# A change to a kernel

A Trainium2 kernel in raw Bass. Each change is traced through the code before it is run; then its result is given, and at the end why.

## The inputs

From the reference program:

~~~python
kernel_name = 'mk_sandwich_d1_jaxref_r8_3863aa'
_drawn_inputs = setup_inputs
def setup_inputs(seed: int=0):
    np.random.seed(seed)
    _w = jnp.asarray
    def _L0_attn_setup():
        import jax, jax.numpy as jnp
        import numpy as np
        D_MODEL = 128
        N_HEADS = 16
        D_HEAD = 64
        BATCH = 4
        SEQ = 256
        NEG = -1000000000.0
        key = jax.random.key(seed)
        k1, k2, k3, k4, k5 = jax.random.split(key, 5)
        x = jax.random.normal(k1, (BATCH, SEQ, D_MODEL), dtype=jnp.float32)
        std = 0.02
        wq = jax.random.normal(k2, (N_HEADS, D_HEAD, D_MODEL), dtype=jnp.float32) * std
        wk = jax.random.normal(k3, (N_HEADS, D_HEAD, D_MODEL), dtype=jnp.float32) * std
        wv = jax.random.normal(k4, (N_HEADS, D_HEAD, D_MODEL), dtype=jnp.float32) * std
        wo = jax.random.normal(k5, (D_MODEL, N_HEADS * D_HEAD), dtype=jnp.float32) * std
        return {'x': x, 'wq': wq, 'wk': wk, 'wv': wv, 'wo': wo}
    _L0_attn_in = _L0_attn_setup()
    def _L0_ffn_setup():
        import jax, jax.numpy as jnp
        import numpy as np
        DIM = 128
        HIDDEN = 384
        SCALE = 1.0 / 127.0
        def _dequant(w_int, dtype):
            return w_int.astype(dtype) * jnp.asarray(SCALE, dtype)
        key = jax.random.key(seed)
        k_x, k_g, k_u, k_d = jax.random.split(key, 4)
        x = jax.random.normal(k_x, (4, 256, DIM), dtype=jnp.float32)
        w_gate = jax.random.randint(k_g, (HIDDEN, DIM), -127, 128, dtype=jnp.int32)
        w_up = jax.random.randint(k_u, (HIDDEN, DIM), -127, 128, dtype=jnp.int32)
        w_down = jax.random.randint(k_d, (DIM, HIDDEN), -127, 128, dtype=jnp.int32)
        return {'x': x, 'w_gate': w_gate, 'w_up': w_up, 'w_down': w_down}
    _L0_ffn_in = _L0_ffn_setup()
    _d = {'L0_attn_x': _L0_attn_in['x'], 'L0_attn_wq': _L0_attn_in['wq'], 'L0_attn_wk': _L0_attn_in['wk'], 'L0_attn_wv': _L0_attn_in['wv'], 'L0_attn_wo': _L0_attn_in['wo'], 'L0_ffn_w_gate': _L0_ffn_in['w_gate'], 'L0_ffn_w_up': _L0_ffn_in['w_up'], 'L0_ffn_w_down': _L0_ffn_in['w_down']}
    _x0 = _d['L0_attn_x']
    _d['L0_attn_x'] = jax.random.normal(jax.random.fold_in(jax.random.key(seed), 1), (4, 1024, 128), dtype=_x0.dtype)
    del _x0
    return _d
def setup_inputs(seed=0):
    import zlib
    import numpy as np
    out = dict(_drawn_inputs(seed))
    spreads = {}
    factors = {}
    for name, (base, spread) in spreads.items():
        noise = np.random.default_rng([zlib.crc32(name.encode()), seed]).standard_normal(out[name].shape)
        drawn = base * np.exp(spread * noise) if base else spread * noise
        out[name] = jnp.asarray(drawn.astype(out[name].dtype))
    for name, factor in factors.items():
        out[name] = (out[name] * factor).astype(out[name].dtype)
    return out
~~~

## The kernel

This version passes the check below.

~~~python
import numpy as np
import concourse.bass as bass
import concourse.mybir as mybir
from concourse.alu_op_type import AluOpType as ALU
from contextlib import ExitStack
F32 = mybir.dt.float32
F16 = mybir.dt.float16
BF16 = mybir.dt.bfloat16
I32 = mybir.dt.int32
ACT = mybir.ActivationFunctionType
AX_X = mybir.AxisListType.X
P = 128
SEQS, SEQ, DIM = 4, 1024, 128
HEADS, HEAD = 16, 64
HID = 384
PAIRS = HEADS // 2
BLOCKS = SEQ // P
CH = 512
HB = HID // P
EPS = 1e-5
W_SCALE = 64.0
Q_EVAC = 1.0 / (W_SCALE * 8)
K_EVAC = 1.0 / W_SCALE
ATT_EPS = EPS * (W_SCALE * W_SCALE) ** 2
FFN_DIV = 127.0
def step_groups(i):
    blocks = [(h, t) for h in range(2) for t in range(i + 1)]
    return [blocks[c:c + 4] for c in range(0, len(blocks), 4)]
STEPS = 2 * BLOCKS
GROUPS = [(s, blk) for s in range(STEPS) for blk in step_groups(s % BLOCKS)]
NG = len(GROUPS)
STEP_GROUPS = [[g for g in range(NG) if GROUPS[g][0] == s] for s in range(STEPS)]
POOL_GROUPS = [g for g in range(NG) if g % 4 == 2]
LAG = 1
BODY_TASKS = [
    ("q", 0, 0), None, ("k", 0, 0), ("q", 0, 1), ("k", 0, 1), ("o", 0, 0), ("v", 0, 0), ("v", 0, 1),
    ("q", 1, 0), ("o", 0, 1), ("k", 1, 0), ("q", 1, 1), ("k", 1, 1), ("o", 1, 0), ("v", 1, 0), ("v", 1, 1),
    ("o", 1, 1),
]
TASK_NO = {t: n for n, t in enumerate([t for t in BODY_TASKS if t])}
BODY_TASK_COUNT = len(TASK_NO)
W_TASKS = 8 + 3
X_TASKS = SEQS * SEQ // CH
FIRST_TASKS = (("q", 0), ("k", 0), ("q", 1), ("k", 1), ("v", 0), ("v", 1))
PRE_TASKS = W_TASKS + X_TASKS + len(FIRST_TASKS)
STACK_DMAS = 12
FFN_TASKS = 2
def build(nc, x, wq, wk, wv, wo, wg, wu, wd, out):
    ctx = ExitStack()
    def sb(name, shape, dt):
        return ctx.enter_context(nc.sbuf_tensor(name, shape, dt))
    def pb(name, shape, dt):
        return ctx.enter_context(nc.psum_tensor(name, shape, dt))
    def sem(name):
        return ctx.enter_context(nc.semaphore(name))
    with ctx:
        x_sb = sb("x_sb", [P, SEQS * BLOCKS, DIM], F32)
        xT_hi = sb("xT_hi", [P, SEQS * SEQ], F16)
        xT_lo = sb("xT_lo", [P, SEQS * SEQ], F16)
        f_int = sb("f_int", [P, 3, HB * P], I32)
        wT_hi = sb("wT_hi", [P, 4, PAIRS * P], F16)
        wT_lo = sb("wT_lo", [P, 4, PAIRS * P], F16)
        fT = sb("fT", [P, 3, HB * P], F16)
        ident = sb("ident", [P, P], F32)
        ident_bf = sb("ident_bf", [P, P], BF16)
        causal = sb("causal", [P, P], BF16)
        zeros = sb("zeros", [P, CH], F16)
        minus_half = sb("minus_half", [P, 8], F32)
        q_hi = sb("q_hi", [P, SEQ], F16)
        q_lo = sb("q_lo", [P, SEQ], F16)
        k_hi = sb("k_hi", [P, SEQ], F16)
        k_lo = sb("k_lo", [P, SEQ], F16)
        q_st = sb("q_st", [P, 2, 2, SEQ], F16)
        kh_st = sb("kh_st", [P, 2, 2, SEQ], F16)
        kl_st = sb("kl_st", [P, 2, 2, SEQ], F16)
        v_hi = sb("v_hi", [P, 2, SEQ], F16)
        v_lo = sb("v_lo", [P, 2, SEQ], F16)
        probs = sb("probs", [P, 2, 2, SEQ], F32)
        negmax = sb("negmax", [P, 4, 2], F32)
        rowsum = sb("rowsum", [P, 4, 2], F32)
        recip = sb("recip", [P, 4, 2], F32)
        pT_hi = sb("pT_hi", [P, 4, CH], F16)
        pT_lo = sb("pT_lo", [P, 4, CH], F16)
        pT_f = sb("pT_f", [P, 2, CH], F32)
        o_n = sb("o_n", [P, BLOCKS, P], F32)
        stage = sb("stage", [P, 2, CH], F32)
        oT_hi = sb("oT_hi", [P, PAIRS * SEQ], F16)
        oT_lo = sb("oT_lo", [P, PAIRS * SEQ], F16)
        w_raw = oT_hi[:, :].bitcast(F32).rearrange("p (w r d) -> p w r d", w=4, r=PAIRS)
        f_raw = oT_lo[:, 0:2 * 3 * HB * P].bitcast(F32).rearrange("p (w c) -> p w c", w=3)
        bst = sb("bst", [P, 8, 6], F32)
        mv = sb("mv", [P, 8, 2], F32)
        veps = sb("veps", [P, 8], F32)
        rstd = sb("rstd", [P, 8], F32)
        yn = sb("yn", [P, 8, DIM], F32)
        x1 = sb("x1", [P, 8, DIM], F32)
        x1n = sb("x1n", [P, 8, DIM], F32)
        x1T_hi = sb("x1T_hi", [P, SEQ], F16)
        x1T_lo = sb("x1T_lo", [P, SEQ], F16)
        t_f = sb("t_f", [P, 2, CH], F32)
        g_f = sb("g_f", [P, 2, CH], F32)
        h_f = sb("h_f", [P, 2, CH], F32)
        h_hi = sb("h_hi", [P, 2, HB, CH], F16)
        h_lo = sb("h_lo", [P, 2, HB, CH], F16)
        scores = pb("scores", [P, 2, SEQ], F32)
        pT = pb("pT", [P, 2, CH], F32)
        o_ps = pb("o_ps", [P, CH], F32)
        misc = pb("misc", [P, CH], F32)
        dma_w = sem("dma_w")
        dma_f = sem("dma_f")
        dma_x = [sem(f"dma_x{i}") for i in range(4)]
        dma_out = sem("dma_out")
        stacked = [sem("stacked0"), sem("stacked1")]
        const_made = sem("const_made")
        const_ready = sem("const_ready")
        f_cast = sem("f_cast")
        ln_x_stats = sem("ln_x_stats")
        ln_x_aggr = sem("ln_x_aggr")
        ln_x_veps = sem("ln_x_veps")
        ln_x_rstd = sem("ln_x_rstd")
        ln_x_done = sem("ln_x_done")
        bank_filled = sem("bank_filled")
        staged = sem("staged")
        hi_split = sem("hi_split")
        split_done = sem("split_done")
        scores_ready = sem("scores_ready")
        max_ready = sem("max_ready")
        probs_ready = sem("probs_ready")
        pT_filled = sem("pT_filled")
        pT_copied = sem("pT_copied")
        lo_by_vector = sem("lo_by_vector")
        lo_by_pool = sem("lo_by_pool")
        pv_done = sem("pv_done")
        recip_ready = sem("recip_ready")
        o_ready = sem("o_ready")
        y_ready = sem("y_ready")
        st1, ag1, ve1, rs1, yn1_done, x1_done = [sem(n) for n in ("st1", "ag1", "ve1", "rs1", "yn1_done", "x1_done")]
        st2, ag2, ve2, rs2, x1n_done = [sem(n) for n in ("st2", "ag2", "ve2", "rs2", "x1n_done")]
        st3, ag3, ve3, rs3, yn3_done, res_done = [sem(n) for n in ("st3", "ag3", "ve3", "rs3", "yn3_done", "res_done")]
        gu_ready, t_ready, g_ready, h_ready, hh_ready, hl_ready, z_ready = [sem(n) for n in (
            "gu_ready", "t_ready", "g_ready", "h_ready", "hh_ready", "hl_ready", "z_ready")]
        held = sem("held")
        RING = 4
        def task_count(n, seq, t):
            return n * BODY_TASK_COUNT + seq * FFN_TASKS + (PRE_TASKS + t + 1)
        pool_before = [len([q for q in POOL_GROUPS if q < g]) for g in range(NG + 1)]
        vec_before = [g - pool_before[g] for g in range(NG + 1)]
        def hi_count(n, seq, pools, tasks):
            return n * (len(POOL_GROUPS) + BODY_TASK_COUNT) + seq * FFN_TASKS + (PRE_HI + pools + tasks)
        PRE_HI = PRE_TASKS - 3
        def group_lo_ready(eng, n, g, before=0):
            if g < 0:
                g += NG
                if g in POOL_GROUPS:
                    eng.wait_ge(lo_by_pool, n * len(POOL_GROUPS) + (pool_before[g + 1] - len(POOL_GROUPS)) + 2)
                else:
                    eng.wait_ge(lo_by_vector, n * (NG - len(POOL_GROUPS)) + (vec_before[g + 1] - vec_before[NG]) + 2)
            elif g in POOL_GROUPS:
                eng.wait_ge(lo_by_pool, n * len(POOL_GROUPS) + pool_before[g + 1] + 2)
            else:
                eng.wait_ge(lo_by_vector, n * (NG - len(POOL_GROUPS)) + vec_before[g + 1] + 2)
        def hold(eng, semaphore, count):
            eng.wait_ge(semaphore, count)
            eng.sem_inc(held, 1)
        block = ctx.enter_context(nc.Block())
        @block.sync
        def _(sp):
            xv = x.rearrange("b (k p) d -> p (b k) d", p=P)
            for i in range(4):
                sp.dma_start(x_sb[:, i * 8:(i + 1) * 8, :], xv[:, i * 8:(i + 1) * 8, :]).then_inc(dma_x[i], 16)
                if i == 0:
                    for w, src in enumerate((wq, wk, wv)):
                        sp.dma_start(w_raw[:, w, :, :],
                                     src.rearrange("(r a) e d -> (a e) r d", a=2)).then_inc(dma_w, 16)
                    sp.dma_start(w_raw[:, 3, :, :], wo.rearrange("d (r c) -> d r c", c=P)).then_inc(dma_w, 16)
                    sp.dma_start(f_int[:, 0, :].rearrange("p (r d) -> p r d", d=DIM),
                                 wg.rearrange("(r p) d -> p r d", p=P)).then_inc(dma_f, 16)
                    sp.dma_start(f_int[:, 1, :].rearrange("p (r d) -> p r d", d=DIM),
                                 wu.rearrange("(r p) d -> p r d", p=P)).then_inc(dma_f, 16)
                    sp.dma_start(f_int[:, 2, :], wd).then_inc(dma_f, 16)
            def stack(buf, q_done, k_done):
                sp.wait_ge(split_done, q_done)
                for h in range(2):
                    rows = slice(h * HEAD, (h + 1) * HEAD)
                    sp.dma_start(q_st[0:HEAD, buf, h, :], q_hi[rows, :]).then_inc(stacked[buf], 16)
                    sp.dma_start(q_st[HEAD:P, buf, h, :], q_lo[rows, :]).then_inc(stacked[buf], 16)
                sp.wait_ge(split_done, k_done)
                for h in range(2):
                    rows = slice(h * HEAD, (h + 1) * HEAD)
                    for dst, src in ((kh_st, k_hi), (kl_st, k_lo)):
                        sp.dma_start(dst[0:HEAD, buf, h, :], src[rows, :]).then_inc(stacked[buf], 16)
                        sp.dma_start(dst[HEAD:P, buf, h, :], src[rows, :]).then_inc(stacked[buf], 16)
            stack(0, PRE_TASKS - 3, PRE_TASKS - 2)
            with sp.Fori(0, SEQS) as seq:
                with sp.Fori(0, SEQS) as j:
                    n = sp.snap(seq * 4 + j)
                    for u in range(2):
                        hold(sp, scores_ready, n * 2 * STEPS + (2 * BLOCKS * u + 1))
                        stack(1 - u, task_count(n, seq, TASK_NO[("q", u, 1)]), task_count(n, seq, TASK_NO[("k", u, 1)]))
                sp.wait_ge(res_done, seq * 2 + 2)
                sp.dma_start(out[bass.ds(seq, 1), :, :].rearrange("b (k p) d -> p (b k) d", p=P),
                             x_sb[:, bass.ds(seq * BLOCKS, BLOCKS), :]).then_inc(dma_out, 16)
            sp.wait_ge(dma_out, 16 * SEQS)
        @block.tensor
        def _(pe):
            mm = nc.tensor.matmul
            def task(count, before, fill):
                if before is not None:
                    pe.wait_ge(staged, before)
                fill().then_inc(bank_filled, 1)
            def transposes(srcs):
                def fill():
                    for c, s in enumerate(srcs):
                        last = nc.tensor.transpose(misc[:, c * P:(c + 1) * P], s, ident[:, :])
                    return last
                return fill
            def proj(kind, pair, seq, half):
                col = pair * P
                def fill():
                    if kind != "v":
                        w = "qk".index(kind)
                        rhs = (xT_hi[:, bass.ds(seq * SEQ + half * CH, CH)], xT_lo[:, bass.ds(seq * SEQ + half * CH, CH)])
                        lhs = (wT_hi[:, w, bass.ds(col, P)], wT_lo[:, w, bass.ds(col, P)])
                        mm(misc[:, :], lhs[0], rhs[0], start=True, stop=False)
                        mm(misc[:, :], lhs[0], rhs[1], start=False, stop=False)
                        return mm(misc[:, :], lhs[1], rhs[0], start=False, stop=True)
                    for c in range(4):
                        o = misc[:, c * P:(c + 1) * P]
                        tok = bass.ds(seq * SEQ + half * CH + c * P, P)
                        mm(o, xT_hi[:, tok], wT_hi[:, 2, bass.ds(col, P)], start=True, stop=False)
                        mm(o, xT_hi[:, tok], wT_lo[:, 2, bass.ds(col, P)], start=False, stop=False)
                        last = mm(o, xT_lo[:, tok], wT_hi[:, 2, bass.ds(col, P)], start=False, stop=True)
                    return last
                return fill
            def step_scores(s, h):
                buf, i = (s // BLOCKS) % 2, s % BLOCKS
                keys = (i + 1) * P
                q = q_st[:, buf, h, i * P:(i + 1) * P]
                for c0 in range(0, keys, CH):
                    c1 = min(c0 + CH, keys)
                    o = scores[:, h, c0:c1]
                    mm(o, q, kh_st[:, buf, h, c0:c1], start=True, stop=False)
                    mm(o, q, kl_st[:, buf, h, c0:c1], start=False, stop=(c1 < keys))
                mm(scores[:, h, i * P:keys], ident_bf[:, :], causal[:, :], start=False,
                   stop=True).then_inc(scores_ready, 1)
            done = 0
            pe.wait_ge(const_ready, 1)
            pe.wait_ge(dma_w, 64)
            for w in range(4):
                for half in range(2):
                    task(None, done if done else None, transposes(
                        [w_raw[:, w, half * 4 + c, :] for c in range(4)]))
                    done += 1
            pe.wait_ge(f_cast, 3)
            for f in range(3):
                task(None, done, transposes([f_raw[:, f, c * P:(c + 1) * P] for c in range(HB)]))
                done += 1
            for g in range(X_TASKS):
                pe.wait_ge(ln_x_done, g + 1)
                task(None, done, transposes([x1n[:, (g % 2) * 4 + c, :] for c in range(4)]))
                done += 1
            pe.wait_ge(split_done, W_TASKS + X_TASKS)
            for kind, half in FIRST_TASKS:
                task(None, done, proj(kind, 0, 0, half))
                done += 1
            pe.wait_ge(stacked[0], 16 * STACK_DMAS)
            step_scores(0, 0)
            step_scores(0, 1)
            pe.sem_inc(pv_done, RING)
            pe.sem_inc(lo_by_vector, 2)
            pe.sem_inc(lo_by_pool, 2)
            pe.sem_inc(pT_copied, 2)
            pe.sem_inc(o_ready, 1)
            pe.sem_inc(pT_filled, 1)
            pe.sem_inc(y_ready, 1)
            with pe.Fori(0, SEQS) as seq:
                with pe.Fori(0, SEQS) as j:
                    n = pe.snap(seq * 4 + j)
                    task_no = 0
                    def pv(g):
                        s, blocks = GROUPS[g]
                        buf, i = (s // BLOCKS) % 2, s % BLOCKS
                        group_lo_ready(pe, n, g)
                        if g == STEP_GROUPS[s][0]:
                            pe.wait_ge(o_ready, n * STEPS + (s + 1))
                        for c, (h, t) in enumerate(blocks):
                            o = o_ps[:, h * HEAD:(h + 1) * HEAD]
                            col = slice(c * P, (c + 1) * P)
                            vs = slice(t * P + h * HEAD, t * P + (h + 1) * HEAD)
                            mm(o, pT_hi[:, g % RING, col], v_hi[:, buf, vs], start=(t == 0), stop=False)
                            mm(o, pT_hi[:, g % RING, col], v_lo[:, buf, vs], start=False, stop=False)
                            last = mm(o, pT_lo[:, g % RING, col], v_hi[:, buf, vs], start=False, stop=(t == i))
                        last.then_inc(pv_done, 1)
                    for s in range(STEPS):
                        u, i = s // BLOCKS, s % BLOCKS
                        nxt = s + 1
                        if nxt % BLOCKS == 0:
                            pe.wait_ge(stacked[1 - u], n * 16 * STACK_DMAS + (u + 1) * 16 * STACK_DMAS)
                        pe.wait_ge(probs_ready, n * 2 * STEPS + (2 * s + 1))
                        step_scores(nxt, 0)
                        t = BODY_TASKS[s]
                        if t:
                            kind, uu, half = t
                            if kind == "o":
                                pe.wait_ge(o_ready, n * STEPS + (uu * BLOCKS + half * 4 + 4 + 1))
                                fill = transposes([o_n[:, half * 4 + c, :] for c in range(4)])
                            else:
                                gp = n * 2 + (u + 1)
                                fill = proj(kind, gp % PAIRS, (gp // PAIRS) % SEQS, half)
                            task(None, task_count(n, seq, task_no - 1), fill)
                            task_no += 1
                        if i in (0, 4):
                            pe.wait_ge(split_done, task_count(n, seq, TASK_NO[("v", 0, i // 4)] if u else i // 4 - 2))
                        for g in STEP_GROUPS[s]:
                            pe.wait_ge(probs_ready, n * 2 * STEPS + (2 * s + 1 + GROUPS[g][1][-1][0]))
                            prev = g - 2
                            if (prev % NG) in POOL_GROUPS:
                                pe.wait_ge(pT_copied, n * NG + (prev + 1 + 2))
                            else:
                                group_lo_ready(pe, n, prev)
                            for c, (h, t) in enumerate(GROUPS[g][1]):
                                last = nc.tensor.transpose(pT[:, g % 2, c * P:(c + 1) * P],
                                                           probs[:, s % 2, h, t * P:(t + 1) * P], ident[:, :])
                            last.then_inc(pT_filled, 1)
                            if g >= LAG:
                                pv(g - LAG)
                            if g == STEP_GROUPS[s][0]:
                                pe.wait_ge(probs_ready, n * 2 * STEPS + (2 * s + 2))
                                step_scores(nxt, 1)
                    for g in range(NG - LAG, NG):
                        pv(g)
                    pe.wait_ge(o_ready, n * STEPS + (STEPS + 1))
                    task(None, task_count(n, seq, task_no - 1), transposes([o_n[:, 4 + c, :] for c in range(4)]))
                    task_no += 1
                    assert task_no == BODY_TASK_COUNT
                nb = pe.snap(seq * 4 + 4)
                pe.wait_ge(split_done, nb * BODY_TASK_COUNT + seq * FFN_TASKS + PRE_TASKS)
                pe.wait_ge(probs_ready, nb * 2 * STEPS + 2)
                for half in range(2):
                    for c in range(4):
                        tok = half * CH + c * P
                        o = scores[:, 0, half * CH + c * P:half * CH + (c + 1) * P]
                        for r in range(PAIRS):
                            w = slice(r * P, (r + 1) * P)
                            a = slice(r * SEQ + tok, r * SEQ + tok + P)
                            mm(o, oT_hi[:, a], wT_hi[:, 3, w], start=(r == 0), stop=False)
                            mm(o, oT_hi[:, a], wT_lo[:, 3, w], start=False, stop=False)
                            last = mm(o, oT_lo[:, a], wT_hi[:, 3, w], start=False, stop=(r == PAIRS - 1))
                    last.then_inc(y_ready, 1)
                for half in range(2):
                    pe.wait_ge(x1n_done, seq * 2 + half + 1)
                    task(None, nb * BODY_TASK_COUNT + seq * FFN_TASKS + (PRE_TASKS + half),
                         transposes([x1n[:, half * 4 + c, :] for c in range(4)]))
                for c in range(2 * HB):
                    half, hb = c // HB, c % HB
                    bank = 1 - c % 2
                    if hb == 0:
                        pe.wait_ge(split_done, nb * BODY_TASK_COUNT + seq * FFN_TASKS + (PRE_TASKS + half + 1))
                    if c >= 2:
                        pe.wait_ge(h_ready, seq * 2 * HB + c - 1)
                    elif c == 1:
                        pe.wait_ge(yn1_done, seq * 2 + 2)
                    for m in range(2):
                        o = scores[:, bank, m * CH:(m + 1) * CH]
                        w = fT[:, m, hb * P:(hb + 1) * P]
                        mm(o, w, x1T_hi[:, half * CH:(half + 1) * CH], start=True, stop=False)
                        last = mm(o, w, x1T_lo[:, half * CH:(half + 1) * CH], start=False, stop=True)
                    last.then_inc(gu_ready, 1)
                for half in range(2):
                    pe.wait_ge(hl_ready, seq * 2 * HB + (half + 1) * HB)
                    for c in range(4):
                        o = pT[:, half, c * P:(c + 1) * P]
                        col = slice(c * P, (c + 1) * P)
                        for hb in range(HB):
                            w = fT[:, 2, hb * P:(hb + 1) * P]
                            mm(o, h_hi[:, half, hb, col], w, start=(hb == 0), stop=False)
                            last = mm(o, h_lo[:, half, hb, col], w, start=False, stop=(hb == HB - 1))
                    last.then_inc(z_ready, 1)
                pe.wait_ge(yn3_done, seq * 2 + 2)
        @block.scalar
        def _(act):
            def copy_task(count_filled, slot, cols, scale, free):
                act.wait_ge(bank_filled, count_filled)
                if free is not None:
                    act.wait_ge(split_done, free)
                nc.scalar.activation(stage[:, slot, 0:cols], misc[:, 0:cols], ACT.Copy, scale=scale).then_inc(staged, 1)
            def task_copy(n, seq, t, kind):
                scale = {"q": Q_EVAC, "k": K_EVAC, "v": 1.0, "o": 1.0}[kind]
                copy_task(task_count(n, seq, t), (PRE_TASKS + t) % 2, CH, scale, task_count(n, seq, t - 2))
            def exp(n, s, first=False):
                def head(h):
                    i = s % BLOCKS
                    keys = (i + 1) * P
                    if first:
                        act.wait_ge(max_ready, h + 1)
                    else:
                        act.wait_ge(max_ready, n * 2 * STEPS + (2 * s + h + 1))
                        if h == 0:
                            act.wait_ge(pT_filled, n * NG + (STEP_GROUPS[s - 2][-1] + 1 + 1 if s >= 2 else 1))
                    nc.scalar.activation(probs[:, s % 2, h, 0:keys], scores[:, h, 0:keys], ACT.Exp,
                                         bias=negmax[:, s % 4, h:h + 1],
                                         accum_out=rowsum[:, s % 4, h:h + 1]).then_inc(probs_ready, 1)
                return head
            done = 0
            for w in range(4):
                for half in range(2):
                    copy_task(done + 1, done % 2, CH, W_SCALE, done - 1 if done >= 2 else None)
                    done += 1
            for f in range(3):
                copy_task(done + 1, done % 2, HB * P, 1.0, done - 1)
                done += 1
            for g in range(X_TASKS):
                copy_task(done + 1, done % 2, CH, 1.0, done - 1)
                done += 1
            for kind, half in FIRST_TASKS:
                scale = {"q": Q_EVAC, "k": K_EVAC, "v": 1.0}[kind]
                copy_task(done + 1, done % 2, CH, scale, done - 1)
                done += 1
            first = exp(None, 0, first=True)
            first(0)
            first(1)
            with act.Fori(0, SEQS) as seq:
                with act.Fori(0, SEQS) as j:
                    n = act.snap(seq * 4 + j)
                    task_no = 0
                    def group_copy(g):
                        cols = len(GROUPS[g][1]) * P
                        act.wait_ge(pT_filled, n * NG + (g + 1 + 1))
                        if g in POOL_GROUPS:
                            k = pool_before[g]
                            act.wait_ge(lo_by_pool, n * len(POOL_GROUPS) + (k + 1))
                            nc.scalar.copy(pT_f[:, k % 2, 0:cols], pT[:, g % 2, 0:cols]).then_inc(pT_copied, 1)
                        else:
                            act.wait_ge(pv_done, n * NG + (g + 1))
                            nc.scalar.copy(pT_hi[:, g % RING, 0:cols], pT[:, g % 2, 0:cols]).then_inc(pT_copied, 1)
                    for s in range(STEPS):
                        nxt = exp(n, s + 1)
                        gs = STEP_GROUPS[s]
                        group_copy(gs[0])
                        nxt(0)
                        for g in gs[1:3]:
                            group_copy(g)
                        nxt(1)
                        for g in gs[3:]:
                            group_copy(g)
                        if BODY_TASKS[s]:
                            task_copy(n, seq, task_no, BODY_TASKS[s][0])
                            task_no += 1
                    task_copy(n, seq, task_no, "o")
                    task_no += 1
                nb = act.snap(seq * 4 + 4)
                for half in range(2):
                    t = nb * BODY_TASK_COUNT + seq * FFN_TASKS + (PRE_TASKS + half)
                    copy_task(t + 1, (PRE_TASKS + half) % 2, CH, 1.0, t - 1)
                for c in range(2 * HB):
                    act.wait_ge(gu_ready, seq * 2 * HB + c + 1)
                    if c >= 2:
                        act.wait_ge(g_ready, seq * 2 * HB + c - 1)
                    nc.scalar.activation(t_f[:, c % 2, :], scores[:, 1 - c % 2, 0:CH], ACT.Tanh,
                                         scale=0.5 / FFN_DIV).then_inc(t_ready, 1)
        @block.vector
        def _(dve):
            tt, ts = nc.vector.tensor_tensor, nc.vector.tensor_scalar
            def row_max(n, s):
                def head(h):
                    keys = (s % BLOCKS + 1) * P
                    if n is None:
                        dve.wait_ge(scores_ready, h + 1)
                    else:
                        dve.wait_ge(scores_ready, n * 2 * STEPS + (2 * s + h + 1))
                    nc.vector.tensor_reduce(negmax[:, s % 4, h:h + 1], scores[:, h, 0:keys], AX_X, ALU.max,
                                            negate=True).then_inc(max_ready, 1)
                return head
            for g in range(X_TASKS):
                if g % 2 == 0:
                    dve.wait_ge(dma_x[g // 2], 16)
                for c in range(4):
                    last = nc.vector.bn_stats(bst[:, (g % 2) * 4 + c, :], x_sb[:, g * 4 + c, :])
                last.then_inc(ln_x_stats, 1)
                dve.wait_ge(ln_x_stats, g + 1)
                if g >= 2:
                    dve.wait_ge(ln_x_rstd, g - 1)
                for c in range(4):
                    last = nc.vector.bn_aggr(mv[:, (g % 2) * 4 + c, :], bst[:, (g % 2) * 4 + c, :])
                last.then_inc(ln_x_aggr, 1)
                dve.wait_ge(ln_x_rstd, g + 1)
                dve.wait_ge(ln_x_aggr, g + 1)
                if g >= 2:
                    dve.wait_ge(bank_filled, W_TASKS + g - 1)
                for c in range(4):
                    k = (g % 2) * 4 + c
                    last = ts(x1n[:, k, :], x_sb[:, g * 4 + c, :], mv[:, k, 0:1], rstd[:, k:k + 1],
                              ALU.subtract, ALU.mult)
                last.then_inc(ln_x_done, 1)
            row_max(None, 0)(0)
            row_max(None, 0)(1)
            with dve.Fori(0, SEQS) as seq:
                with dve.Fori(0, SEQS) as j:
                    n = dve.snap(seq * 4 + j)
                    def group_lo(g):
                        if g in POOL_GROUPS:
                            return
                        cols = len(GROUPS[g][1]) * P
                        dve.wait_ge(pT_copied, n * NG + (g + 1 + 2))
                        tt(pT_lo[:, g % RING, 0:cols], pT[:, g % 2, 0:cols], pT_hi[:, g % RING, 0:cols],
                           ALU.subtract).then_inc(lo_by_vector, 1)
                    def reciprocal(s):
                        dve.wait_ge(probs_ready, n * 2 * STEPS + (2 * s + 2))
                        nc.vector.reciprocal(recip[:, s % 4, :], rowsum[:, s % 4, :]).then_inc(recip_ready, 1)
                    def normalise(s):
                        dve.wait_ge(recip_ready, n * STEPS + (s + 1))
                        dve.wait_ge(pv_done, n * NG + (STEP_GROUPS[s][-1] + 1 + RING))
                        if s % 4 == 0:
                            u, half = s // BLOCKS, (s % BLOCKS) // 4
                            before = (0, half) if u == 1 else None
                            if before:
                                dve.wait_ge(bank_filled, task_count(n, seq, TASK_NO[("o",) + before]))
                            else:
                                dve.wait_ge(bank_filled, task_count(n, seq, -1))
                        tt(o_n[:, s % BLOCKS, :].rearrange("p (h e) -> p h e", h=2),
                           o_ps[:, 0:P].rearrange("p (h e) -> p h e", h=2),
                           recip[:, s % 4, :].unsqueeze(2).to_broadcast([P, 2, HEAD]), ALU.mult).then_inc(o_ready, 1)
                    for s in range(STEPS):
                        nxt = row_max(n, s + 1)
                        gs = STEP_GROUPS[s]
                        nxt(0)
                        if s:
                            reciprocal(s - 1)
                        group_lo(gs[0])
                        if s:
                            normalise(s - 1)
                        nxt(1)
                        for g in gs[1:]:
                            group_lo(g)
                    reciprocal(STEPS - 1)
                    normalise(STEPS - 1)
                def layernorm_stats(count, stats, aggr, k0, src, free=None):
                    for c in range(4):
                        last = nc.vector.bn_stats(bst[:, k0 + c, :], src(c))
                    last.then_inc(stats, 1)
                    hold(dve, stats, count)
                    for c in range(4):
                        last = nc.vector.bn_aggr(mv[:, k0 + c, :], bst[:, k0 + c, :])
                    last.then_inc(aggr, 1)
                def apply_norm(done, dst, k0, src):
                    for c in range(4):
                        k = k0 + c
                        last = ts(dst[:, k, :], src(c), mv[:, k, 0:1], rstd[:, k:k + 1], ALU.subtract, ALU.mult)
                    last.then_inc(done, 1)
                def y_block(half):
                    return lambda c: scores[:, 0, half * CH + c * P:half * CH + (c + 1) * P]
                for half in range(2):
                    dve.wait_ge(y_ready, seq * 2 + (half + 1 + 1))
                    layernorm_stats(seq * 2 + half + 1, st1, ag1, half * 4, y_block(half))
                for half in range(2):
                    dve.wait_ge(rs1, seq * 2 + half + 1)
                    dve.wait_ge(ag1, seq * 2 + half + 1)
                    apply_norm(yn1_done, yn, half * 4, y_block(half))
                for half in range(2):
                    dve.wait_ge(x1_done, seq * 2 + half + 1)
                    layernorm_stats(seq * 2 + half + 1, st2, ag2, half * 4, lambda c: x1[:, half * 4 + c, :])
                for half in range(2):
                    dve.wait_ge(rs2, seq * 2 + half + 1)
                    dve.wait_ge(ag2, seq * 2 + half + 1)
                    apply_norm(x1n_done, x1n, half * 4, lambda c: x1[:, half * 4 + c, :])
                for c in range(2 * HB):
                    k = seq * 2 * HB + c + 1
                    bank = 1 - c % 2
                    dve.wait_ge(t_ready, k)
                    nc.vector.scalar_tensor_tensor(out=g_f[:, c % 2, :], in0=t_f[:, c % 2, :], scalar=1.0,
                                                   in1=scores[:, bank, 0:CH], op0=ALU.add,
                                                   op1=ALU.mult).then_inc(g_ready, 1)
                    dve.wait_ge(g_ready, k)
                    if c >= 2:
                        dve.wait_ge(hl_ready, k - 2)
                    nc.vector.scalar_tensor_tensor(out=h_f[:, c % 2, :], in0=scores[:, bank, CH:2 * CH],
                                                   scalar=0.5 / (FFN_DIV * FFN_DIV), in1=g_f[:, c % 2, :],
                                                   op0=ALU.mult, op1=ALU.mult).then_inc(h_ready, 1)
                def z_block(half):
                    return lambda c: pT[:, half, c * P:(c + 1) * P]
                for half in range(2):
                    dve.wait_ge(z_ready, seq * 2 + half + 1)
                    layernorm_stats(seq * 2 + half + 1, st3, ag3, half * 4, z_block(half))
                for half in range(2):
                    dve.wait_ge(rs3, seq * 2 + half + 1)
                    dve.wait_ge(ag3, seq * 2 + half + 1)
                    apply_norm(yn3_done, yn, half * 4, z_block(half))
        @block.gpsimd
        def _(pool):
            gp = nc.gpsimd
            hi_done = [0]
            gp.memset(ident[:, :], 0.0)
            gp.memset(ident_bf[:, :], 0.0)
            gp.memset(causal[:, :], 0.0)
            gp.memset(zeros[:, :], 0.0)
            gp.memset(minus_half[:, :], -0.5).then_inc(const_made, 1)
            pool.wait_ge(const_made, 1)
            for m in (ident, ident_bf):
                gp.affine_select(out=m[:, :], in_=m[:, :], compare_op=ALU.not_equal, fill=1.0, base=0,
                                 pattern=[[-1, P]], channel_multiplier=1)
            gp.affine_select(out=causal[:, :], in_=causal[:, :], compare_op=ALU.is_ge, fill=-1e30, base=0,
                             pattern=[[-1, P]], channel_multiplier=1).then_inc(const_ready, 1)
            pool.wait_ge(dma_f, 48)
            for f in range(3):
                gp.tensor_copy(f_raw[:, f, :], f_int[:, f, :]).then_inc(f_cast, 1)
            def split(src, hi, lo, hi_count, moving=False):
                pool.sem_inc(held, 1)
                if moving:
                    gp.tensor_tensor(hi, src, zeros[:, :], ALU.add).then_inc(hi_split, 1)
                else:
                    gp.tensor_scalar(hi, src, 1.0, 0.0, ALU.mult, ALU.add).then_inc(hi_split, 1)
                pool.wait_ge(hi_split, hi_count)
                return gp.tensor_tensor(lo, src, hi, ALU.subtract)
            def make_rstd(count, aggr, veps_sem, rs_sem, k0, eps):
                hold(pool, aggr, count)
                gp.tensor_scalar(veps[:, k0:k0 + 4], mv[:, k0:k0 + 4, 1], eps, None, ALU.add).then_inc(veps_sem, 1)
                pool.wait_ge(veps_sem, count)
                gp.tensor_tensor(rstd[:, k0:k0 + 4], veps[:, k0:k0 + 4], minus_half[:, 0:4],
                                 ALU.pow).then_inc(rs_sem, 1)
            done = 0
            for w in range(4):
                for half in range(2):
                    pool.wait_ge(staged, done + 1)
                    dst = slice(half * CH, (half + 1) * CH)
                    split(stage[:, done % 2, :], wT_hi[:, w, dst], wT_lo[:, w, dst], done + 1).then_inc(split_done, 1)
                    done += 1
            hi_done = done
            for f in range(3):
                pool.wait_ge(staged, done + 1)
                gp.tensor_scalar(fT[:, f, :], stage[:, done % 2, 0:HB * P], 1.0, 0.0, ALU.mult,
                                 ALU.add).then_inc(split_done, 1)
                done += 1
            for g in range(X_TASKS + 1):
                if g < X_TASKS:
                    make_rstd(g + 1, ln_x_aggr, ln_x_veps, ln_x_rstd, (g % 2) * 4, EPS)
                if g >= 1:
                    pool.wait_ge(staged, done + 1)
                    dst = slice((g - 1) * CH, g * CH)
                    hi_done += 1
                    split(stage[:, done % 2, :], xT_hi[:, dst], xT_lo[:, dst], hi_done).then_inc(split_done, 1)
                    done += 1
            for kind, half in FIRST_TASKS:
                pool.wait_ge(staged, done + 1)
                hi, lo = {"q": (q_hi, q_lo), "k": (k_hi, k_lo), "v": (v_hi[:, 0, :], v_lo[:, 0, :])}[kind]
                dst = slice(half * CH, (half + 1) * CH)
                hi_done += 1
                split(stage[:, done % 2, :], hi[:, dst], lo[:, dst], hi_done).then_inc(split_done, 1)
                done += 1
            assert done == PRE_TASKS and hi_done == PRE_HI
            with pool.Fori(0, SEQS) as seq:
                with pool.Fori(0, SEQS) as j:
                    n = pool.snap(seq * 4 + j)
                    task_no = 0
                    pools = 0
                    def split_task(t, pools):
                        kind, uu, half = [b for b in BODY_TASKS if b][t]
                        pool.wait_ge(staged, task_count(n, seq, t))
                        src = stage[:, (PRE_TASKS + t) % 2, :]
                        if kind == "o":
                            if uu == 0:
                                pool.wait_ge(y_ready, seq * 2 + 1)
                            dst = bass.ds(j * 2 * SEQ + (uu * SEQ + half * CH), CH)
                            hi, lo = oT_hi[:, dst], oT_lo[:, dst]
                        else:
                            dst = slice(half * CH, (half + 1) * CH)
                            if kind == "v":
                                hi, lo = v_hi[:, 1 - uu, dst], v_lo[:, 1 - uu, dst]
                                if half == 0:
                                    pool.wait_ge(pv_done, n * NG + (NG // 2 * uu + RING))
                            else:
                                a, b = {"q": (q_hi, q_lo), "k": (k_hi, k_lo)}[kind]
                                hi, lo = a[:, dst], b[:, dst]
                                if half == 0:
                                    pool.wait_ge(stacked[uu], (n + 1) * 16 * STACK_DMAS)
                        split(src, hi, lo, hi_count(n, seq, pools, t + 1), kind == "o").then_inc(split_done, 1)
                    for s in range(STEPS):
                        for g in STEP_GROUPS[s]:
                            if g in POOL_GROUPS:
                                cols = len(GROUPS[g][1]) * P
                                pool.wait_ge(pT_copied, n * NG + (g + 1 + 2))
                                pool.wait_ge(pv_done, n * NG + (g + 1))
                                pools += 1
                                split(pT_f[:, (pools - 1) % 2, 0:cols], pT_hi[:, g % RING, 0:cols],
                                      pT_lo[:, g % RING, 0:cols],
                                      hi_count(n, seq, pools, task_no)).then_inc(lo_by_pool, 1)
                        if BODY_TASKS[s]:
                            split_task(task_no, pools)
                            task_no += 1
                    split_task(task_no, pools)
                    task_no += 1
                nb = pool.snap(seq * 4 + 4)
                for half in range(2):
                    make_rstd(seq * 2 + half + 1, ag1, ve1, rs1, half * 4, ATT_EPS)
                for half in range(2):
                    pool.wait_ge(yn1_done, seq * 2 + half + 1)
                    gp.tensor_tensor(x1[:, half * 4:half * 4 + 4, :],
                                     x_sb[:, bass.ds(seq * 8 + half * 4, 4), :],
                                     yn[:, half * 4:half * 4 + 4, :], ALU.add).then_inc(x1_done, 1)
                for half in range(2):
                    make_rstd(seq * 2 + half + 1, ag2, ve2, rs2, half * 4, EPS)
                for half in range(2):
                    pool.wait_ge(staged, nb * BODY_TASK_COUNT + seq * FFN_TASKS + (PRE_TASKS + half + 1))
                    dst = slice(half * CH, (half + 1) * CH)
                    split(stage[:, (PRE_TASKS + half) % 2, :], x1T_hi[:, dst], x1T_lo[:, dst],
                          hi_count(nb, seq, 0, half + 1)).then_inc(split_done, 1)
                for c in range(2 * HB):
                    half, hb = c // HB, c % HB
                    k = seq * 2 * HB + c + 1
                    hold(pool, h_ready, k)
                    gp.tensor_scalar(h_hi[:, half, hb, :], h_f[:, c % 2, :], 1.0, 0.0, ALU.mult,
                                     ALU.add).then_inc(hh_ready, 1)
                    pool.wait_ge(hh_ready, k)
                    gp.tensor_tensor(h_lo[:, half, hb, :], h_f[:, c % 2, :], h_hi[:, half, hb, :],
                                     ALU.subtract).then_inc(hl_ready, 1)
                for half in range(2):
                    make_rstd(seq * 2 + half + 1, ag3, ve3, rs3, half * 4, EPS * FFN_DIV * FFN_DIV)
                for half in range(2):
                    hold(pool, yn3_done, seq * 2 + half + 1)
                    gp.tensor_tensor(x_sb[:, bass.ds(seq * BLOCKS + half * 4, 4), :], x1[:, half * 4:half * 4 + 4, :],
                                     yn[:, half * 4:half * 4 + 4, :], ALU.add).then_inc(res_done, 1)
_INS = ["L0_attn_x", "L0_attn_wq", "L0_attn_wk", "L0_attn_wv", "L0_attn_wo",
        "L0_ffn_w_gate", "L0_ffn_w_up", "L0_ffn_w_down"]
def kernel(**inputs):
    import concourse.bacc as _bacc
    from concourse.bass_utils import run_bass_kernel_spmd as _run
    nc = _bacc.Bacc("TRN2", target_bir_lowering=False, num_devices=1)
    arrays, args = {}, []
    for name in _INS:
        a = np.ascontiguousarray(inputs[name])
        arrays[f"in_{name}"] = a
        args.append(nc.dram_tensor(f"in_{name}", a.shape, mybir.dt.from_np(a.dtype), kind="ExternalInput").ap())
    out = nc.dram_tensor("out_0", (SEQS, SEQ, DIM), F32, kind="ExternalOutput").ap()
    build(nc, *args, out)
    r = _run(nc, [arrays], core_ids=[0])
    return r.results[0]["out_0"]
~~~

## The check

Each version is built for the chip and then run in the instruction-level simulator with its race detector on. The run must end, and the outputs must be finite and agree with the reference within bounds. A version can fail by a data race, a semaphore race, a deadlock, NaN or inf, wrong values, a read of memory that it has not written, or a refusal by the build. The simulator fills memory that was never written with NaN and refuses most reads of bytes that still belong to an earlier tile. The race detector takes semaphore waits and drains, with what follows from them, as order. Queue order serves between TensorE's matmuls and transposes, except in the row-tile case below; on another engine it does not order a compute instruction's write after an earlier compute instruction's read, whatever the distance. It also counts as data races, when nothing orders them, two engines on one PSUM bank and 32-partition quadrant, reads included; two matmuls from different row tiles of one tiling mode into one bank and quadrant; and two Pool instructions in which different Q7 cores both read or both write the same 16 partitions, the cores being counted from each operand's start partition. A wait on an engine's compute instruction covers its earlier compute instructions. Most reads of SBUF or PSUM bytes last written under another tensor's name are refused, padding included.

## Change 1, to the kernel above

~~~diff
--- before.py
+++ after.py
@@ -30,8 +30,10 @@
 GROUPS = [(s, blk) for s in range(STEPS) for blk in step_groups(s % BLOCKS)]
 NG = len(GROUPS)
 STEP_GROUPS = [[g for g in range(NG) if GROUPS[g][0] == s] for s in range(STEPS)]
+LAST_GROUPS = [gs[-1] for gs in STEP_GROUPS]
 POOL_GROUPS = [g for g in range(NG) if g % 4 == 2]
-LAG = 1
+RING = 8
+LAG = 3
 BODY_TASKS = [
     ("q", 0, 0), None, ("k", 0, 0), ("q", 0, 1), ("k", 0, 1), ("o", 0, 0), ("v", 0, 0), ("v", 0, 1),
     ("q", 1, 0), ("o", 0, 1), ("k", 1, 0), ("q", 1, 1), ("k", 1, 1), ("o", 1, 0), ("v", 1, 0), ("v", 1, 1),
@@ -79,8 +81,8 @@
         negmax = sb("negmax", [P, 4, 2], F32)
         rowsum = sb("rowsum", [P, 4, 2], F32)
         recip = sb("recip", [P, 4, 2], F32)
-        pT_hi = sb("pT_hi", [P, 4, CH], F16)
-        pT_lo = sb("pT_lo", [P, 4, CH], F16)
+        pT_hi = sb("pT_hi", [P, RING, CH], F16)
+        pT_lo = sb("pT_lo", [P, RING, CH], F16)
         pT_f = sb("pT_f", [P, 2, CH], F32)
         o_n = sb("o_n", [P, BLOCKS, P], F32)
         stage = sb("stage", [P, 2, CH], F32)
@@ -97,9 +99,9 @@
         x1n = sb("x1n", [P, 8, DIM], F32)
         x1T_hi = sb("x1T_hi", [P, SEQ], F16)
         x1T_lo = sb("x1T_lo", [P, SEQ], F16)
-        t_f = sb("t_f", [P, 2, CH], F32)
-        g_f = sb("g_f", [P, 2, CH], F32)
-        h_f = sb("h_f", [P, 2, CH], F32)
+        t_f = probs[:, 1, 0, :].rearrange("p (a c) -> p a c", a=2)
+        g_f = probs[:, 1, 1, :].rearrange("p (a c) -> p a c", a=2)
+        h_f = o_n[:, :, :].rearrange("p (a k) c -> p a (k c)", a=2)
         h_hi = sb("h_hi", [P, 2, HB, CH], F16)
         h_lo = sb("h_lo", [P, 2, HB, CH], F16)
         scores = pb("scores", [P, 2, SEQ], F32)
@@ -140,7 +142,6 @@
         gu_ready, t_ready, g_ready, h_ready, hh_ready, hl_ready, z_ready = [sem(n) for n in (
             "gu_ready", "t_ready", "g_ready", "h_ready", "hh_ready", "hl_ready", "z_ready")]
         held = sem("held")
-        RING = 4
         def task_count(n, seq, t):
             return n * BODY_TASK_COUNT + seq * FFN_TASKS + (PRE_TASKS + t + 1)
         pool_before = [len([q for q in POOL_GROUPS if q < g]) for g in range(NG + 1)]
@@ -522,18 +523,17 @@
                            recip[:, s % 4, :].unsqueeze(2).to_broadcast([P, 2, HEAD]), ALU.mult).then_inc(o_ready, 1)
                     for s in range(STEPS):
                         nxt = row_max(n, s + 1)
-                        gs = STEP_GROUPS[s]
                         nxt(0)
-                        if s:
-                            reciprocal(s - 1)
-                        group_lo(gs[0])
-                        if s:
-                            normalise(s - 1)
-                        nxt(1)
-                        for g in gs[1:]:
+                        reciprocal(s)
+                        for g in STEP_GROUPS[s]:
+                            if g >= LAG and g - LAG in LAST_GROUPS:
+                                normalise(GROUPS[g - LAG][0])
                             group_lo(g)
-                    reciprocal(STEPS - 1)
-                    normalise(STEPS - 1)
+                            if g == STEP_GROUPS[s][0]:
+                                nxt(1)
+                    for g in range(NG - LAG, NG):
+                        if g in LAST_GROUPS:
+                            normalise(GROUPS[g][0])
                 def layernorm_stats(count, stats, aggr, k0, src, free=None):
                     for c in range(4):
                         last = nc.vector.bn_stats(bst[:, k0 + c, :], src(c))
~~~

### Trace

1. The hunks in order.
 - Constants: `LAST_GROUPS` is added, `RING = 8` moves to module level, and `LAG` goes from 1 to 3.
 - SBUF: `pT_hi` and `pT_lo` grow to `RING` slots.
 - FFN scratch: `t_f` and `g_f` become views of `probs[:, 1, ...]`, and `h_f` becomes a view of `o_n`.
 - The local `RING = 4` is deleted.
 - Vector loop: `reciprocal(s)` moves a step earlier, `normalise` runs when `g - LAG` is a last group, `nxt(1)` follows the first `group_lo`, and a tail covers `range(NG - LAG, NG)`. The semaphores involved include `recip_ready`, `pv_done`, `o_ready` and `probs_ready`.

2. Group numbering. `step_groups(i)` has 2(i+1) blocks cut in fours, so steps 0 to 7 hold 1, 1, 2, 2, 3, 3, 4, 4 groups, which is 20. Two such runs give NG = 40. By step: s0 {0}, s1 {1}, s2 {2,3}, s3 {4,5}, s4 {6,7,8}, s5 {9,10,11}, s6 {12..15}, s7 {16..19}, s8 {20}, s9 {21}, s10 {22,23}, s11 {24,25}, s12 {26,27,28}. `LAST_GROUPS` therefore begins 0, 1, 3, 5, 8, 11, 15, 19, 20, 21, 23, 25, 28.

3. Ring slots. `pT_hi[:, g % RING]` is written by Scalar after `act.wait_ge(pv_done, n * NG + (g + 1))`, or by Pool after the same count. `pe.sem_inc(pv_done, RING)` seeds 8, so g = 8 waits for 9, meaning pv(0) is complete. That is the previous user of slot 0. NG = 40 is a multiple of 8, so the slots line up across iterations. Pool's `v` wait and `normalise` both carry `+ RING`, which is now 8, consistently. The slot reuse closes on that `pv_done` wait.

4. Space. The rings add 2 x 4 x 512 x 2 = 8192 bytes per partition, while `t_f`, `g_f` and `h_f` give back 3 x 4096 = 12288. The total falls.

5. The views. `probs[:, 1, 0, :]` has 1024 fp32 and splits into 2 x 512. `o_n` of 8 x 128 becomes 2 x 512 with contiguous runs. The accesses remain fp32 SBUF operands, and each FFN read follows a write through the same view (`t_ready`, `g_ready`, `h_ready`). Could Vector's `h_f` write meet the last transposes reading `o_n`? Those transposes precede `y_ready`, on which Vector waits before the FFN. Could `t_f` in probs slot 1 clash with step 15's transposes? They also precede PE's later `gu_ready`, on which Scalar waits. In the next sequence, `exp` on slot 1 follows Vector's max for step 1, which Vector issues after its own waits on `rs3`. Those come after Pool work that waited for the final FFN chunk. These close.

6. `reciprocal(s)` one step early: could it overwrite `recip[s % 4]` while `normalise(s - 4)` still reads it? For s = 4, `normalise(0)` increments `o_ready` to 2. PE's pv(1) waits for 2 and runs at g = 4 in step 3, before `step_scores(4, 1)`. Vector waits on that `scores_ready` in `nxt(1)` of step 3, before `reciprocal(4)`. The write follows the read.

7. The per-group cycle between PE and Vector. PE at group g transposes g, then runs pv(g-3). Vector at group g, if g-3 is a last group, waits in `normalise` on `pv_done` for g-3, and only then runs `group_lo(g)`. PE's transpose of g needs `group_lo` of g-2, issued earlier by Vector, or only `pT_copied` where g-2 is a Pool group. pv(g-3) needs the low half of g-3, from Vector or Pool, also earlier. If g-3 opens a step, its `o_ready` needs the normalise triggered by g-4, which Vector runs at g-1. No cycle appears here.

8. The other PE waits on `o_ready` are the "o" tasks in `BODY_TASKS`, whose placement the diff leaves alone. They run before the step's own groups: `pe.wait_ge(o_ready, n * STEPS + (uu * BLOCKS + half * 4 + 4 + 1))`. The normalise they require now comes three groups after the step's last group.
 - Step 5, ("o",0,0): needs count 5, so `normalise(3)`. The last group of step 3 is 5, so pv(5) and `normalise(3)` fall at g = 8, in step 4. Satisfied.
 - Step 9, `BODY_TASKS[9]` = ("o",0,1): needs 0 + 0 + 4 + 4 + 1 = 9 at n = 0. The seed is 1, so eight normalises are needed, the eighth being `normalise(7)`.

9. Is `normalise(7)` reachable before PE passes step 9's task? The last group of step 7 is 19. Its pv runs on PE at g = 22, by `if g >= LAG: pv(g - LAG)`. Group 22 belongs to step 10. On entering step 9, PE has transposed through g = 20 and issued pv through 17. The highest finished normalise is `normalise(6)`: its last group is 15, so it runs at g = 18. `o_ready` is therefore 1 + 7 = 8.

10. Check for another increment. `o_ready` is raised only by `pe.sem_inc(o_ready, 1)` once before the loop and by each `normalise`. On Vector, `normalise(7)` sits at g = 22 and also waits `pv_done` for 19 + 1 + 8 = 28, while PE has supplied 18 + 8 = 26 by then. PE is a single instruction stream: it waits for `o_ready` 9 before transposing 21, so it never reaches g = 22 and pv(19). Vector halts in step 9's `group_lo(21)` waiting for a copy of an untransposed group, or earlier on what depends on it. The wait cannot be met on any schedule. With the former `LAG = 1`, pv(19) ran at g = 20 in step 8, which resolves the difference from the passing code.

11. The remaining "o" tasks, briefly. Step 13's ("o",1,0) needs `normalise(11)`: last group 25, run at g = 28 in step 12, which would be in time. The final ("o",1,1) comes after the pv tail. Only the step 9 task is misplaced.

12. Weighing. Steps 3 to 6 found no earlier race, space fault or unwritten read in the first nine steps of the first iteration. Step 10's wait is certain and occurs at seq 0, j 0. The forecast is a hang: PE waits for `o_ready` 9, whose increment depends on PE's own later pv(19).

Verdict before the run: it deadlocks (chance of passing: 3 in 100).

### Result

The version deadlocked.

~~~text
DeadlockException: Deadlock detected!
simulate(): machine quiescent with 6 timeline(s) still parked — deadlock:
  Core 0: ACT waits for PE, PE waits for DVE, DVE waits for ACT.
  The program has branches, so an instruction said to be still to come may never run.
  Core 0: ACT is stuck at I-2473 (EventSemaphore, just before kernel.py:436): pT_filled (Sem124) is 22 and must be >= 23. PE I-399 (Matmult, kernel.py:323) adds 1 on each pass of its loop, and PE is stuck in that loop at I-1097; 39 more instructions would add to it.
  Core 0: PE is stuck at I-1097 (RegisterAlu, just before kernel.py:215): o_ready (Sem130) is 8 and must be >= 9. DVE I-2953 (TensorTensor, kernel.py:521) adds 1 on each pass of its loop, and DVE is stuck in that loop at I-3112; 15 more instructions would add to it.
  Core 0: DVE is stuck at I-3112 (TensorTensor, kernel.py:506): pT_copied (Sem125) is 23 and must be >= 24. ACT I-2222 (TensorCopy, kernel.py:436) adds 1 on each pass of its loop, and ACT is stuck in that loop at I-2473; 39 more instructions would add to it.
  Core 0: SP is stuck at I-130 (DMACopy, kernel.py:186): split_done (Sem120) is 33 and must be >= 36. PL I-3660 (TensorTensor, kernel.py:613) adds 1 on each pass of its loop, and PL is stuck in that loop at I-3808; 17 more instructions would add to it.
  Core 0: PL is stuck at I-3808 (EventSemaphore, just before kernel.py:609): staged (Sem118) is 33 and must be >= 34. ACT I-2248 (Activation, kernel.py:387) adds 1 on each pass of its loop, and ACT is stuck in that loop at I-2473; 17 more instructions would add to it.
~~~

## Trying a fix

Steps 8 to 10 of the trace found this: PE's `o_ready` is 8 and must be >= 9, the wait of ("o", 0, 1) in step 9, while `normalise(7)` needs pv(19), which PE issues at group 22. A repair must place that task at step 11 or later and before `normalise(12)`, keeping `LAG = 3`.

~~~diff
--- before.py
+++ after.py
@@ -37,5 +37,5 @@
 BODY_TASKS = [
     ("q", 0, 0), None, ("k", 0, 0), ("q", 0, 1), ("k", 0, 1), ("o", 0, 0), ("v", 0, 0), ("v", 0, 1),
-    ("q", 1, 0), ("o", 0, 1), ("k", 1, 0), ("q", 1, 1), ("k", 1, 1), ("o", 1, 0), ("v", 1, 0), ("v", 1, 1),
+    ("q", 1, 0), ("k", 1, 0), ("q", 1, 1), ("o", 0, 1), ("k", 1, 1), ("o", 1, 0), ("v", 1, 0), ("v", 1, 1),
     ("o", 1, 1),
 ]
~~~

At step 11 PE has passed group 22, so pv(19) and `normalise(7)` can supply count 9. `normalise(12)` overwrites `o_n` only at group 31 in step 13, after its `bank_filled` wait. `TASK_NO` and the task order on all engines follow the list, and k and q halves still precede the stacking waits. The task count and space are unchanged. The remaining risk is a race in the `probs` or `o_n` views that the hang hid; the waits appear to cover them. Chance of passing: 90 in 100.

The patched version passed the check.

The run confirms that the hang is gone and no race shows in the full run; the patched version was not run on a chip. The patch cures the fault and keeps `RING = 8` and `LAG = 3`. It gives up two steps of slack before `normalise(12)`. The "must place" of the try holds only for a mend in the table: issuing pv(18) and pv(19) before step 9's wait, with Vector's `normalise(7)` moved ahead of its `group_lo(21)`, is another place, at the cost of lag there. The pv calls alone would not do, because Vector would still wait in `group_lo(21)` for a transpose that PE issues after that wait.

## Why change 1 failed

An engine may not wait for a count whose increment depends on an instruction that it issues later itself. PE runs in one program order, and the "o" tasks kept their fixed steps while `pv` moved three groups behind the transposes.

In the passing kernel, `LAG = 1` let `pv(19)` run at group 20, and `normalise(7)` came in step 8, before the task.

The Trainium skill's page on debugging hangs names unsatisfiable semaphore waits as a cause of hangs, so a chip would likely hang too (not run).

The trace in hindsight. Steps 8 to 10 decided it, and they hold. Recounted, the group lists, the 26 against 28 on `pv_done`, and the 8192 and 12288 bytes hold as well. Step 6 tests only s = 4 and does not recount the other slots. The failing run does not test steps 3 to 6 beyond the first nine steps; the patched version keeps `RING = 8`, `LAG = 3` and the views, and its pass supports those steps under this check. The trace named no second fault, and the run of the patched version showed none.

To carry over. When a change delays a software-pipelined stage, recount every wait on the semaphores of that stage and of the stages it feeds from tasks placed at fixed steps, and check that the increment needed does not depend on a later instruction of the same waiting engine.
